# A change to a kernel

A Trainium2 kernel in Tile for eight cores. Each change is traced through the code before it is run; then its result is given, and at the end why.

## The inputs

From the reference program:

~~~python
kernel_name = 'mk_sandwich_d1_jaxref_r8_4f4f7a'
_drawn_inputs = setup_float32
def setup_float32(seed: int=0):
    np.random.seed(seed)
    _w = jnp.asarray
    def _L0_attn_setup():
        import jax, jax.numpy as jnp
        import numpy as np
        B, S, D = (4, 128, 128)
        H, M = (16, 64)
        HD = D // H
        key = jax.random.key(0)
        ks = jax.random.split(key, 8)
        return {'query': jax.random.normal(ks[0], (B, S, D), dtype=jnp.float32), 'w_qkv': jax.random.normal(ks[1], (3 * D, D), dtype=jnp.float32) * D ** (-0.5), 'b_qkv': jax.random.normal(ks[2], (3 * D,), dtype=jnp.float32) * 0.02, 'w_out': jax.random.normal(ks[3], (D, D), dtype=jnp.float32) * D ** (-0.5), 'b_out': jax.random.normal(ks[4], (D,), dtype=jnp.float32) * 0.02, 'freq_q': jax.random.normal(ks[5], (H, M, HD), dtype=jnp.float32), 'freq_k': jax.random.normal(ks[6], (H, M, HD), dtype=jnp.float32), 'freq_v': jax.random.normal(ks[7], (H, M, HD), dtype=jnp.float32)}
    _L0_attn_in = _L0_attn_setup()
    def _L0_ffn_setup():
        import jax, jax.numpy as jnp
        import numpy as np
        B, S, H, F, E, K = (2, 128, 128, 256, 8, 2)
        key = jax.random.key(0)
        ks = jax.random.split(key, 5)
        scale_h = 1.0 / np.sqrt(H)
        scale_f = 1.0 / np.sqrt(F)
        return {'inputs': jax.random.normal(ks[0], (B, S, H), dtype=jnp.float32), 'router_w': jax.random.normal(ks[1], (H, E), dtype=jnp.float32) * scale_h, 'w1': jax.random.normal(ks[2], (E, H, F), dtype=jnp.float32) * scale_h, 'w3': jax.random.normal(ks[3], (E, H, F), dtype=jnp.float32) * scale_h, 'w2': jax.random.normal(ks[4], (E, F, H), dtype=jnp.float32) * scale_f}
    _L0_ffn_in = _L0_ffn_setup()
    _d = {'L0_attn_query': _L0_attn_in['query'], 'L0_attn_w_qkv': _L0_attn_in['w_qkv'], 'L0_attn_b_qkv': _L0_attn_in['b_qkv'], 'L0_attn_w_out': _L0_attn_in['w_out'], 'L0_attn_b_out': _L0_attn_in['b_out'], 'L0_attn_freq_q': _L0_attn_in['freq_q'], 'L0_attn_freq_k': _L0_attn_in['freq_k'], 'L0_attn_freq_v': _L0_attn_in['freq_v'], 'L0_ffn_router_w': _L0_ffn_in['router_w'], 'L0_ffn_w1': _L0_ffn_in['w1'], 'L0_ffn_w3': _L0_ffn_in['w3'], 'L0_ffn_w2': _L0_ffn_in['w2']}
    _x0 = _d['L0_attn_query']
    _d['L0_attn_query'] = jax.random.normal(jax.random.fold_in(jax.random.key(0), 1), (8, 512, 128), dtype=_x0.dtype)
    del _x0
    return _d
def setup_float32(seed=0):
    import zlib
    import numpy as np
    out = dict(_drawn_inputs(seed))
    spreads = {}
    factors = {'L0_attn_b_out': 3.857}
    for name, (base, spread) in spreads.items():
        noise = np.random.default_rng([zlib.crc32(name.encode()), seed]).standard_normal(out[name].shape)
        drawn = base * np.exp(spread * noise) if base else spread * noise
        out[name] = jnp.asarray(drawn.astype(out[name].dtype))
    for name, factor in factors.items():
        out[name] = (out[name] * factor).astype(out[name].dtype)
    return out
def setup_inputs():
    return {k: jnp.asarray(v).astype(jnp.bfloat16) for k, v in setup_float32(0).items()}
~~~

## The kernel

This version passes the check below. Lines that stand in the diff are not repeated here, as marked.

~~~python
import numpy as np
import ml_dtypes
from concourse import mybir
from concourse.libnrt import (
    PhysicalAddress,
    get_dma_mask_from_physical,
    logical_to_physical_core_id,
)
F32 = mybir.dt.float32
BF16 = mybir.dt.bfloat16
ALU = mybir.AluOpType
ACTF = mybir.ActivationFunctionType
AX = mybir.AxisListType
POOL = mybir.EngineType.Pool
SP = mybir.EngineType.SP
S, D, H, M, HD, E, FF = 512, 128, 16, 64, 8, 8, 256
EPS = 1e-5
def input_shard_spec():
    return {"L0_attn_query": (("core_a", "core_b", "hbm"), None, None)}
def _constants():
    t = np.arange(S)
    f = np.arange(M)
# ... lines 23 to 49 stand in the diff
        tc.psum_pool(name="ps", bufs=1) as ps,
    ):
        _n = [0]
# ... lines 53 to 347 stand in the diff
~~~

## The check

Each version is built for the chip and then run in the instruction-level simulator with its race detector on. The run must end, and the outputs must be finite and agree with the reference within bounds. A version can fail by a data race, a semaphore race, a deadlock, NaN or inf, wrong values, a read of memory that it has not written, or a refusal by the build. The simulator fills memory that was never written with NaN and refuses most reads of bytes that still belong to an earlier tile. Tile gives a tile its slot at its first write; tiles of one tag take their slots in the order in which the code first writes them, while other ready work may be reordered; a deadlock over slots is found when the kernel is built. The race detector takes semaphore waits and drains, with what follows from them, as order. Queue order serves between TensorE's matmuls and transposes, except in the row-tile case below; on another engine it does not order a compute instruction's write after an earlier compute instruction's read, whatever the distance. It also counts as data races, when nothing orders them, two engines on one PSUM bank and 32-partition quadrant, reads included; two matmuls from different row tiles of one tiling mode into one bank and quadrant; and two Pool instructions in which different Q7 cores both read or both write the same 16 partitions, the cores being counted from each operand's start partition. A wait on an engine's compute instruction covers its earlier compute instructions. Most reads of SBUF or PSUM bytes last written under another tensor's name are refused, padding included.

## Change 1, to the kernel above

~~~diff
--- before.py
+++ after.py
@@ -23,27 +23,22 @@
     ang = 2.0 * np.pi * ((t[:, None] * f[None, :]) % S) / S
     dft = np.concatenate([np.cos(ang), np.sin(ang)], axis=1)
     dft_p = dft.reshape(128, 4, 128)
-    inv = np.ascontiguousarray(dft_p.transpose(2, 1, 0))
+    inv = np.ascontiguousarray(dft_p.transpose(2, 1, 0)).reshape(128, 512)
     blk = (np.arange(128)[:, None] // HD == np.arange(128)[None, :] // HD).astype(np.float32)
-    ident = np.eye(128)
-    center = np.eye(128) - 1.0 / 128
-    e0 = np.zeros((128, 256))
-    e0[0, 0] = 512.0
-    e0[0, 128] = 1.0
-    c32 = np.concatenate([inv.reshape(128, 512), blk, e0[:, 128:]], axis=1).astype(np.float32)
-    c16 = np.concatenate([ident, center, e0], axis=1).astype(ml_dtypes.bfloat16)
-    d16 = inv.reshape(128, 512).astype(ml_dtypes.bfloat16)
-    return dft_p.reshape(128, 512).astype(np.float32), c32, c16, d16
+    c16 = np.concatenate([np.eye(128), np.eye(128) - 1.0 / 128], axis=1).astype(ml_dtypes.bfloat16)
+    return (dft_p.reshape(128, 512).astype(np.float32), blk, inv.astype(np.float32),
+            inv.astype(ml_dtypes.bfloat16), c16)
 def kernel(tc, ins, outs):
     nc = tc.nc
     V, A, P, PE, SY = nc.vector, nc.scalar, nc.gpsimd, nc.tensor, nc.sync
     x_d = ins["L0_attn_query"]
     out_d = outs[0]
-    np_dft, np_c32, np_c16, np_d16 = _constants()
+    np_dft, np_blk, np_d32, np_d16, np_c16 = _constants()
     dft_d = nc.inline_tensor(np_dft, name="k_dft")
-    c32_d = nc.inline_tensor(np_c32, name="k_c32")
+    blk_d = nc.inline_tensor(np_blk, name="k_blk")
+    d32_d = nc.inline_tensor(np_d32, name="k_d32")
+    d16_d = nc.inline_tensor(np_d16, name="k_d16")
     c16_d = nc.inline_tensor(np_c16, name="k_c16")
-    d16_d = nc.inline_tensor(np_d16, name="k_d16")
     with (
         tc.sbuf_pool(name="sb", bufs=1) as sb,
         tc.sbuf_pool(name="work", bufs=4) as wk,
@@ -53,295 +48,396 @@
         def T(shape, dt=F32, name=None):
             _n[0] += 1
             return sb.tile(list(shape), dt, name=name or f"t{_n[0]}")
-        def PS(tag, bufs=3):
+        def PS(tag):
             _n[0] += 1
-            return ps.tile([128, 512], F32, name=f"p{_n[0]}", tag=tag, bufs=bufs)
-        x = T([128, 4, 128], BF16, "x")
-        SY.dma_start(out=x[:], in_=x_d[0].rearrange("(p c) d -> p c d", c=4))
-        c16 = T([128, 512], BF16, "c16")
-        A.dma_start(out=c16[:], in_=c16_d[:, :])
-        dft = T([128, 4, 128], F32, "dft")
-        SY.dma_start(out=dft[:], in_=dft_d[:, :].rearrange("p (c f) -> p c f", c=4))
-        wq = T([128, 3, 128], BF16, "wq")
-        A.dma_start(out=wq[:], in_=ins["L0_attn_w_qkv"][:, :].rearrange("(j o) d -> o j d", j=3))
-        fr = T([128, 128], BF16, "fr")
-        P.dma_start(out=fr[0:64].rearrange("m (h d) -> m h d", h=H), in_=ins["L0_attn_freq_q"][:, :, :].rearrange("h m d -> m h d"))
-        P.dma_start(out=fr[64:128].rearrange("m (h d) -> m h d", h=H), in_=ins["L0_attn_freq_k"][:, :, :].rearrange("h m d -> m h d"))
-        frv = T([64, 128], BF16, "frv")
-        P.dma_start(out=frv[:].rearrange("m (h d) -> m h d", h=H), in_=ins["L0_attn_freq_v"][:, :, :].rearrange("h m d -> m h d"))
-        wo = T([128, 128], BF16, "wo")
-        SY.dma_start(out=wo[:], in_=ins["L0_attn_w_out"][:, :])
-        rw = T([128, 8], BF16, "rw")
-        SY.dma_start(out=rw[:], in_=ins["L0_ffn_router_w"][:, :])
-        bo = T([128, 1], BF16, "bo")
-        SY.dma_start(out=bo[:], in_=ins["L0_attn_b_out"][:].rearrange("(p a) -> p a", a=1))
-        bq = T([1, 384], BF16, "bq")
-        SY.dma_start(out=bq[:], in_=ins["L0_attn_b_qkv"][:].rearrange("(a p) -> a p", a=1))
-        c32 = T([128, 768], F32, "c32")
-        A.dma_start(out=c32[:], in_=c32_d[:, :])
-        d16 = T([128, 4, 128], BF16, "d16")
-        A.dma_start(out=d16[:], in_=d16_d[:, :].rearrange("p (c f) -> p c f", c=4))
-        w1 = T([128, E, FF], BF16, "w1")
-        w3 = T([128, E, FF], BF16, "w3")
-        w2 = T([128, E, 2, 128], BF16, "w2")
-        SY.dma_start(out=w1[:], in_=ins["L0_ffn_w1"][:, :, :].rearrange("e h f -> h e f"))
-        SY.dma_start(out=w3[:], in_=ins["L0_ffn_w3"][:, :, :].rearrange("e h f -> h e f"))
-        SY.dma_start(out=w2[:], in_=ins["L0_ffn_w2"][:, :, :].rearrange("e (p g) h -> p e g h", g=2))
-        ident, center = c16[:, 0:128], c16[:, 128:256]
-        e512, e1 = c16[0:1, 256:384], c16[0:1, 384:512]
-        d32 = c32[:, 0:512].rearrange("p (c f) -> p c f", c=4)
-        blk = c32[:, 512:640]
-        e1_32 = c32[0:1, 640:768]
-        epst = T([128, 1], F32, "epst")
-        V.memset(epst[:], EPS)
-        mhalf = T([128, 4], F32, "mhalf")
-        P.memset(mhalf[:], -0.5)
-        prod = T([128, 2, 65], F32, "prod")
-        P.memset(prod[:], 0.0)
-        A.preload_act_table_set("natural_log_exp_and_others")
+            return ps.tile([128, 512], F32, name=f"p{_n[0]}", tag=tag, bufs=2)
         recv = T([128, 8, 4, 128], BF16, "recv")
-        s1 = T([128, 4])
-        V.reduce_sum(s1[:], x[:], axis=AX.X)
-        q1 = T([128, 4])
-        junk = T([128, 4, 128], BF16, "junk")
-        for c in range(4):
-            A.activation(junk[:, c], x[:, c], ACTF.Square, accum_out=q1[:, c:c + 1])
-        mean = T([128, 4], F32, "mean")
-        V.tensor_scalar(mean[:], s1[:], 1.0 / 128, None, ALU.mult)
-        nm2 = T([128, 4])
-        V.scalar_tensor_tensor(nm2[:], s1[:], -1.0 / 16384, s1[:], ALU.mult, ALU.mult)
-        var1 = T([128, 4], F32, "var1")
-        V.scalar_tensor_tensor(var1[:], q1[:], 1.0 / 128, nm2[:], ALU.mult, ALU.add)
-        lnv = T([128, 4])
-        A.activation(lnv[:], var1[:], ACTF.Ln, bias=epst[:])
-        r1 = T([128, 4], F32, "r1")
-        A.activation(r1[:], lnv[:], ACTF.Exp, scale=-0.5)
-        xh = T([128, 4, 128], F32, "xh")
-        for c in range(4):
-            V.tensor_scalar(xh[:, c], x[:, c], mean[:, c:c + 1], r1[:, c:c + 1], ALU.subtract, ALU.mult)
-        xf_ps = PS("u")
-        for c in range(4):
-            PE.matmul(xf_ps[:, 0:128], xh[:, c], dft[:, c], start=(c == 0), stop=(c == 3))
-        xf = T([128, 128], F32, "xf")
-        V.tensor_copy(xf[:], xf_ps[:, 0:128])
-        wt_ps = PS("g")
-        for j in range(3):
-            PE.matmul(wt_ps[:, j * 128:(j + 1) * 128], wq[:, j], ident, start=True, stop=True)
-        wt = T([128, 3, 128], F32, "wt")
-        A.copy(wt[:].rearrange("p j d -> p (j d)"), wt_ps[:, 0:384])
-        f_ps = PS("g")
-        PE.matmul(f_ps[:, 0:128], fr[:], ident, start=True, stop=True)
-        PE.matmul(f_ps[:, 128:192], frv[:], ident[0:64, 0:64], start=True, stop=True)
-        ft = T([128, 192], F32, "ft")
-        A.copy(ft[:], f_ps[:, 0:192])
-        gqk = T([128, 64], F32, "gqk")
-        P.tensor_tensor(gqk[:], ft[:, 0:64], ft[:, 64:128], ALU.mult)
-        rwc_ps = PS("g")
-        PE.matmul(rwc_ps[:, 0:8], center, rw[:], start=True, stop=True)
-        rwc_hi = T([128, 8], BF16, "rwc_hi")
-        V.tensor_copy(rwc_hi[:], rwc_ps[:, 0:8])
-        rwc_lo = T([128, 8], BF16, "rwc_lo")
-        V.tensor_tensor(rwc_lo[:], rwc_ps[:, 0:8], rwc_hi[:], ALU.subtract)
-        wo_ps = PS("g")
-        PE.matmul(wo_ps[:, 0:128], wo[:], center, start=True, stop=True)
-        PE.matmul(wo_ps[:, 128:136], wo[:], rwc_hi[:], start=True, stop=False)
-        PE.matmul(wo_ps[:, 128:136], wo[:], rwc_lo[:], start=False, stop=True)
-        PE.matmul(wo_ps[0:1, 144:272], bo[:], center, start=True, stop=True)
-        PE.matmul(wo_ps[0:1, 272:280], bo[:], rwc_hi[:], start=True, stop=False)
-        PE.matmul(wo_ps[0:1, 272:280], bo[:], rwc_lo[:], start=False, stop=True)
-        woc = T([128, 128], BF16, "woc")
-        A.copy(woc[:], wo_ps[:, 0:128])
-        we = T([128, 8], F32, "we")
-        V.tensor_copy(we[:], wo_ps[:, 128:136])
-        boc = T([1, 128], BF16, "boc")
-        A.copy(boc[:], wo_ps[0:1, 144:272])
-        bext = T([1, 8], F32, "bext")
-        V.tensor_copy(bext[:], wo_ps[0:1, 272:280])
-        xt_ps = PS("g")
-        for c in range(4):
-            PE.matmul(xt_ps[:, c * 128:(c + 1) * 128], x[:, c], ident, start=True, stop=True)
-        xt = T([128, 512], BF16, "xt")
-        A.copy(xt[:], xt_ps[:])
-        xz_ps = PS("g")
-        for c in range(4):
-            PE.matmul(xz_ps[:, c * 8:c * 8 + 8], xt[:, c * 128:(c + 1) * 128], rwc_hi[:], start=True, stop=False)
-            PE.matmul(xz_ps[:, c * 8:c * 8 + 8], xt[:, c * 128:(c + 1) * 128], rwc_lo[:], start=False, stop=True)
-        xz = T([128, 4, 8], F32, "xz")
-        V.tensor_copy(xz[:].rearrange("p c e -> p (c e)"), xz_ps[:, 0:32])
-        w2s = T([128, 16], F32, "w2s")
-        w2c = T([128, E, 2, 128], BF16, "w2c")
-        w2f = w2[:].rearrange("p e g h -> p (e g) h")
-        w2cf = w2c[:].rearrange("p e g h -> p (e g) h")
-        for i in range(4):
-            V.reduce_sum(w2s[:, i * 4:i * 4 + 4], w2f[:, i * 4:i * 4 + 4], axis=AX.X)
-        w2mf = T([128, 16], F32, "w2mf")
-        V.tensor_scalar(w2mf[:], w2s[:], 1.0 / 128, None, ALU.mult)
-        for i in range(4):
-            P.tensor_tensor(w2cf[:, i * 4:i * 4 + 4], w2f[:, i * 4:i * 4 + 4],
-                            w2mf[:, i * 4:i * 4 + 4].unsqueeze(2).to_broadcast([128, 4, 128]), ALU.subtract)
-        qkv_ps = {}
-        for j, tag in ((1, "u"), (0, "u"), (2, "u")):
-            t = PS(tag)
-            PE.matmul(t[:, 0:128], bq[:, j * 128:(j + 1) * 128], e512, start=True, stop=False)
-            PE.matmul(t[:, 0:128], wt[:, j], xf[:], start=False, stop=True)
-            qkv_ps[j] = t
-        kg = T([128, 2, 64], F32, "kg")
-        V.tensor_tensor(kg[:], qkv_ps[1][:, 0:128].rearrange("p (r f) -> p r f", r=2),
-                        gqk[:].unsqueeze(1).to_broadcast([128, 2, 64]), ALU.mult)
-        V.tensor_tensor(prod[:, :, 0:64], qkv_ps[0][:, 0:128].rearrange("p (r f) -> p r f", r=2), kg[:], ALU.mult)
-        vf = T([128, 2, 64], F32, "vf")
-        V.tensor_tensor(vf[:], qkv_ps[2][:, 0:128].rearrange("p (r f) -> p r f", r=2),
-                        ft[:, 128:192].unsqueeze(1).to_broadcast([128, 2, 64]), ALU.mult)
-        sc_ps = PS("y", 2)
-        PE.matmul(sc_ps[:, 0:65], blk, prod[:, 0], start=True, stop=False)
-        PE.matmul(sc_ps[:, 0:65], blk, prod[:, 1], start=False, stop=True)
-        nmx = T([128, 1], F32, "nmx")
-        V.reduce_max(nmx[:], sc_ps[:, 0:65], axis=AX.X, negate=True)
-        ex = T([128, 65], F32, "ex")
-        den0 = T([128, 1], F32, "den0")
-        A.activation(ex[:], sc_ps[:, 0:65], ACTF.Exp, bias=nmx[:], accum_out=den0[:])
-        den = T([128, 1], F32, "den")
-        V.scalar_tensor_tensor(den[:], ex[:, 64:65], float(S - M - 1), den0[:], ALU.mult, ALU.add)
-        rden = T([128, 1], F32, "rden")
-        V.reciprocal(rden[:], den[:])
-        o16 = T([128, 2, 64], BF16, "o16")
-        o32 = T([128, 2, 64], F32, "o32")
-        exb = ex[:, 0:64].unsqueeze(1).to_broadcast([128, 2, 64])
-        V.scalar_tensor_tensor(o16[:], exb, rden[:], vf[:], ALU.mult, ALU.mult)
-        V.scalar_tensor_tensor(o32[:], exb, rden[:], vf[:], ALU.mult, ALU.mult)
-        ow_ps = PS("u")
-        PE.matmul(ow_ps[:, 0:128], e1, boc[:], start=True, stop=False)
-        PE.matmul(ow_ps[:, 0:128], o16[:].rearrange("p r f -> p (r f)"), woc[:], start=False, stop=True)
-        oe_ps = PS("u")
-        PE.matmul(oe_ps[:, 0:8], e1_32, bext[:], start=True, stop=False)
-        PE.matmul(oe_ps[:, 0:8], o32[:].rearrange("p r f -> p (r f)"), we[:], start=False, stop=True)
-        ow = T([128, 128], BF16, "ow")
-        V.tensor_copy(ow[:], ow_ps[:, 0:128])
-        oe = T([128, 8], F32, "oe")
-        V.tensor_copy(oe[:], oe_ps[:, 0:8])
-        a_ps = [PS("g"), PS("g")]
-        for c in range(4):
-            PE.matmul(a_ps[c // 2][:, (c % 2) * 128:(c % 2) * 128 + 128], d16[:, c], ow[:], start=True, stop=True)
-        az_ps = PS("y", 2)
-        for c in range(4):
-            PE.matmul(az_ps[:, c * 8:c * 8 + 8], d32[:, c], oe[:], start=True, stop=True)
-        def a_c(c):
-            return a_ps[c // 2][:, (c % 2) * 128:(c % 2) * 128 + 128]
-        qa = T([128, 4], F32, "qa")
-        sxa = T([128, 4], F32, "sxa")
-        for c in range(4):
-            A.activation(junk[:, c], a_c(c), ACTF.Square, accum_out=qa[:, c:c + 1])
-        junk2 = T([128, 4, 128], BF16, "junk2")
-        for c in range(4):
-            V.scalar_tensor_tensor(junk2[:, c], a_c(c), 1.0, x[:, c], ALU.mult, ALU.mult, accum_out=sxa[:, c:c + 1])
-        lna = T([128, 4])
-        A.activation(lna[:], qa[:], ACTF.Ln, bias=epst[:], scale=1.0 / 128)
-        ra = T([128, 4], F32, "ra")
-        A.activation(ra[:], lna[:], ACTF.Exp, scale=-0.5)
-        u_ = T([128, 4])
-        V.tensor_tensor(u_[:], qa[:], ra[:], ALU.mult)
-        w_ = T([128, 4])
-        V.scalar_tensor_tensor(w_[:], sxa[:], 2.0, u_[:], ALU.mult, ALU.add)
-        w2_ = T([128, 4])
-        V.tensor_tensor(w2_[:], w_[:], ra[:], ALU.mult)
-        v2 = T([128, 4])
-        V.scalar_tensor_tensor(v2[:], w2_[:], 1.0 / 128, var1[:], ALU.mult, ALU.add)
-        ln2 = T([128, 4])
-        A.activation(ln2[:], v2[:], ACTF.Ln, bias=epst[:])
-        r2 = T([128, 4], F32, "r2")
-        A.activation(r2[:], ln2[:], ACTF.Exp, scale=-0.5)
-        A.preload_act_table(ACTF.Silu)
-        x1 = T([128, 4, 128], F32, "x1")
-        for c in range(4):
-            V.scalar_tensor_tensor(x1[:, c], a_c(c), ra[:, c:c + 1], x[:, c], ALU.mult, ALU.add)
-        xh2 = T([128, 4, 128], BF16, "xh2")
-        for c in range(4):
-            V.tensor_scalar(xh2[:, c], x1[:, c], mean[:, c:c + 1], r2[:, c:c + 1], ALU.subtract, ALU.mult)
-        xT_ps = PS("g")
-        for c in range(4):
-            PE.matmul(xT_ps[:, c * 128:(c + 1) * 128], xh2[:, c], ident, start=True, stop=True)
-        xT = T([128, 512], BF16, "xT")
-        A.copy(xT[:], xT_ps[:])
-        z = T([128, 4, 8], F32, "z")
-        V.tensor_tensor(z[:], az_ps[:, 0:32].rearrange("p (c e) -> p c e", c=4),
-                        ra[:].unsqueeze(2).to_broadcast([128, 4, 8]), ALU.mult)
-        z2 = T([128, 4, 8], F32, "z2")
-        V.tensor_tensor(z2[:], z[:], xz[:], ALU.add)
-        mx = T([128, 4, 8], F32, "mx")
-        for c in range(4):
-            V.max(mx[:, c], z2[:, c])
-        dz = T([128, 4])
-        V.tensor_tensor(dz[:], mx[:, :, 0], mx[:, :, 1], ALU.subtract)
-        dl = T([128, 4])
-        V.tensor_tensor(dl[:], dz[:], r2[:], ALU.mult)
-        th = T([128, 4])
-        A.activation(th[:], dl[:], ACTF.Tanh, scale=0.5)
-        pa = T([128, 4])
-        pb = T([128, 4])
-        V.tensor_scalar(pa[:], th[:], 0.5, 0.5, ALU.mult, ALU.add)
-        V.tensor_scalar(pb[:], th[:], -0.5, 0.5, ALU.mult, ALU.add)
-        ma = T([128, 4, 8])
-        mb = T([128, 4, 8])
-        V.tensor_tensor(ma[:], z2[:], mx[:, :, 0:1].to_broadcast([128, 4, 8]), ALU.is_equal)
-        V.tensor_tensor(mb[:], z2[:], mx[:, :, 1:2].to_broadcast([128, 4, 8]), ALU.is_equal)
-        ca = T([128, 4, 8])
-        cb = T([128, 4, 8])
-        V.tensor_tensor(ca[:], ma[:], pa[:].unsqueeze(2).to_broadcast([128, 4, 8]), ALU.mult)
-        V.tensor_tensor(cb[:], mb[:], pb[:].unsqueeze(2).to_broadcast([128, 4, 8]), ALU.mult)
-        comb = T([128, 4, 8], BF16, "comb")
-        V.tensor_tensor(comb[:], ca[:], cb[:], ALU.add)
-        xs = T([128, E, 512], BF16, "xs")
-        with tc.collective(replica_groups=[list(range(8))], shared_outs=[recv[:]], sems=2) as cc:
-            for hf in range(2):
-                ts = slice(hf * 256, hf * 256 + 256)
-                y_ps = [PS("y", 2), PS("y", 2)]
-                for e in range(E):
-                    g_ps = PS("g")
-                    for f2 in range(2):
-                        PE.matmul(g_ps[:, f2 * 256:f2 * 256 + 256], w1[:, e, f2::2], xT[:, ts], start=True, stop=True)
-                    sg = wk.tile([128, 512], BF16, name=f"sg{hf}{e}", tag="sg", bufs=8)
-                    A.activation(sg[:], g_ps[:], ACTF.Silu)
-                    cb_ps = PS("u")
-                    for c in range(2):
-                        PE.matmul(cb_ps[:, c * 128:c * 128 + 128],
-                                  comb[:, 2 * hf + c, e:e + 1].to_broadcast([128, 128]), ident, start=True, stop=True)
-                    if hf == 0:
-                        V.tensor_tensor(xs[:, e, ts], cb_ps[:, 0:256], xT[:, ts], ALU.mult)
-                    else:
-                        cbs = wk.tile([128, 256], BF16, name=f"cbs{hf}{e}", tag="cbs", bufs=4)
-                        A.copy(cbs[:], cb_ps[:, 0:256])
-                        P.tensor_tensor(xs[:, e, ts], cbs[:], xT[:, ts], ALU.mult)
-                    u_ps = PS("u")
-                    for f2 in range(2):
-                        PE.matmul(u_ps[:, f2 * 256:f2 * 256 + 256], w3[:, e, f2::2], xs[:, e, ts], start=True, stop=True)
-                    hh = wk.tile([128, 512], BF16, name=f"hh{hf}{e}", tag="hh", bufs=4)
-                    V.tensor_tensor(hh[:], u_ps[:], sg[:], ALU.mult)
-                    for c in range(2):
-                        for f2 in range(2):
-                            PE.matmul(y_ps[c][:, 0:128], hh[:, f2 * 256 + c * 128:f2 * 256 + c * 128 + 128],
-                                      w2c[:, e, f2], start=(e == 0 and f2 == 0), stop=(e == E - 1 and f2 == 1))
-                qy = T([128, 2], F32, f"qy{hf}")
-                for c in range(2):
-                    A.activation(junk[:, c], y_ps[c][:, 0:128], ACTF.Square, accum_out=qy[:, c:c + 1])
-                vy = T([128, 2], F32, f"vy{hf}")
-                V.tensor_scalar(vy[:], qy[:], 1.0 / 128, EPS, ALU.mult, ALU.add)
-                ry = T([128, 2], F32, f"ry{hf}")
-                P.tensor_tensor(ry[:], vy[:], mhalf[:, 0:2], ALU.pow)
-                for c in range(2):
-                    V.scalar_tensor_tensor(recv[:, 0, 2 * hf + c], y_ps[c][:, 0:128], ry[:, c:c + 1],
-                                           x1[:, 2 * hf + c], ALU.mult, ALU.add)
-                half = slice(2 * hf, 2 * hf + 2)
-                for arm in tc.SwitchCoreId([POOL, SP]):
-                    r = arm.logical % 8
-                    base = arm.logical - r
-                    phys = lambda lg: logical_to_physical_core_id(lg, arm.node_id_4, trn_type="TRN2")
-                    if r:
-                        dst = PhysicalAddress.from_phys(phys(base))
-                        cc.remote_dma(recv[:, r, half], recv[:, 0, half], remote_sem=cc.sems[hf],
-                                      pid=dst.pnc, routing_id=dst.rid,
-                                      dma_engine_mask=get_dma_mask_from_physical(phys(arm.logical), phys(base)))
-                    else:
-                        cc.wait_entry_barrier(synchronizes=[recv[:, 1:8, half]])
-                        total = sum(bin(get_dma_mask_from_physical(phys(base + k), phys(base))).count("1") for k in range(1, 8))
-                        cc.wait_inc(cc.sems[hf], total, acquire=[recv[:, 1:8, half]])
-                        SY.dma_start(out=out_d[:, :, :].rearrange("b (p c) d -> p b c d", c=4)[:, :, half], in_=recv[:, :, half])
+        with (
+            tc.manual_schedule(),
+            tc.collective(replica_groups=[list(range(8))], shared_outs=[recv[:]], sems=2) as cc,
+        ):
+            _body(tc, nc, ins, x_d, out_d, dft_d, blk_d, d32_d, d16_d, c16_d, T, PS, wk, recv, cc)
+def _body(tc, nc, ins, x_d, out_d, dft_d, blk_d, d32_d, d16_d, c16_d, T, PS, wk, recv, cc):
+    V, A, P, PE, SY = nc.vector, nc.scalar, nc.gpsimd, nc.tensor, nc.sync
+    x = T([128, 4, 128], BF16, "x")
+    SY.dma_start(out=x[:], in_=x_d[0].rearrange("(p c) d -> p c d", c=4))
+    c16 = T([128, 256], BF16, "c16")
+    SY.dma_start(out=c16[:], in_=c16_d[:, :])
+    wq = T([128, 3, 128], BF16, "wq")
+    SY.dma_start(out=wq[:], in_=ins["L0_attn_w_qkv"][:, :].rearrange("(j o) d -> o j d", j=3))
+    dft = T([128, 4, 128], F32, "dft")
+    SY.dma_start(out=dft[:], in_=dft_d[:, :].rearrange("p (c f) -> p c f", c=4))
+    fr = T([128, 128], BF16, "fr")
+    P.dma_start(out=fr[0:64].rearrange("m (h d) -> m h d", h=H), in_=ins["L0_attn_freq_q"][:, :, :].rearrange("h m d -> m h d"))
+    P.dma_start(out=fr[64:128].rearrange("m (h d) -> m h d", h=H), in_=ins["L0_attn_freq_k"][:, :, :].rearrange("h m d -> m h d"))
+    frv = T([64, 128], BF16, "frv")
+    P.dma_start(out=frv[:].rearrange("m (h d) -> m h d", h=H), in_=ins["L0_attn_freq_v"][:, :, :].rearrange("h m d -> m h d"))
+    wo = T([128, 128], BF16, "wo")
+    SY.dma_start(out=wo[:], in_=ins["L0_attn_w_out"][:, :])
+    rw = T([128, 8], BF16, "rw")
+    SY.dma_start(out=rw[:], in_=ins["L0_ffn_router_w"][:, :])
+    bo = T([128, 1], BF16, "bo")
+    SY.dma_start(out=bo[:], in_=ins["L0_attn_b_out"][:].rearrange("(p a) -> p a", a=1))
+    bq = T([1, 384], BF16, "bq")
+    SY.dma_start(out=bq[:], in_=ins["L0_attn_b_qkv"][:].rearrange("(a p) -> a p", a=1))
+    blk = T([128, 128], F32, "blk")
+    SY.dma_start(out=blk[:], in_=blk_d[:, :])
+    w1 = T([128, E, FF], BF16, "w1")
+    w3 = T([128, E, FF], BF16, "w3")
+    w2 = T([128, E, 2, 128], BF16, "w2")
+    SY.dma_start(out=w2[:], in_=ins["L0_ffn_w2"][:, :, :].rearrange("e (p g) h -> p e g h", g=2))
+    d16 = T([128, 4, 128], BF16, "d16")
+    SY.dma_start(out=d16[:], in_=d16_d[:, :].rearrange("p (c f) -> p c f", c=4))
+    d32 = T([128, 4, 128], F32, "d32")
+    SY.dma_start(out=d32[:], in_=d32_d[:, :].rearrange("p (c f) -> p c f", c=4))
+    SY.dma_start(out=w1[:], in_=ins["L0_ffn_w1"][:, :, :].rearrange("e h f -> h e f"))
+    SY.dma_start(out=w3[:], in_=ins["L0_ffn_w3"][:, :, :].rearrange("e h f -> h e f"))
+    ident, center = c16[:, 0:128], c16[:, 128:256]
+    A.preload_act_table_set("natural_log_exp_and_others")
+    wz = T([128, 512], BF16, "wz")
+    V.memset(wz[:], 0.0)
+    epst = T([128, 1], F32, "epst")
+    V.memset(epst[:], EPS)
+    mhalf = T([128, 4], F32, "mhalf")
+    V.memset(mhalf[:], -0.5)
+    prod = T([128, 2, 65], F32, "prod")
+    V.memset(prod[:], 0.0)
+    e512 = T([1, 128], BF16, "e512")
+    V.memset(e512[:], 0.0)
+    V.memset(e512[:, 0:1], 512.0)
+    e1 = T([1, 128], BF16, "e1")
+    V.memset(e1[:], 0.0)
+    V.memset(e1[:, 0:1], 1.0)
+    e1_32 = T([1, 128], F32, "e1_32")
+    V.memset(e1_32[:], 0.0)
+    V.memset(e1_32[:, 0:1], 1.0)
+    def warm(n, cols=512):
+        t = PS("c")
+        for _ in range(n):
+            PE.matmul(t[:, 0:cols], wz[:, 0:128], wz[:, 0:cols], start=True, stop=True)
+    warm(5)
+    s1 = T([128, 4])
+    V.reduce_sum(s1[:], x[:], axis=AX.X)
+    q1 = T([128, 4])
+    junk = T([128, 4, 128], BF16, "junk")
+    for c in range(3):
+        A.activation(junk[:, c], x[:, c], ACTF.Square, accum_out=q1[:, c:c + 1])
+    V.scalar_tensor_tensor(junk[:, 3], x[:, 3], 1.0, x[:, 3], ALU.mult, ALU.mult, accum_out=q1[:, 3:4])
+    nm2 = T([128, 4])
+    V.scalar_tensor_tensor(nm2[:], s1[:], -1.0 / 16384, s1[:], ALU.mult, ALU.mult)
+    var1 = T([128, 4], F32, "var1")
+    V.scalar_tensor_tensor(var1[:], q1[:], 1.0 / 128, nm2[:], ALU.mult, ALU.add)
+    lnv = T([128, 4])
+    A.activation(lnv[:], var1[:], ACTF.Ln, bias=epst[:])
+    r1 = T([128, 4], F32, "r1")
+    A.activation(r1[:], lnv[:], ACTF.Exp, scale=-0.5)
+    xt_ps = PS("y")
+    for c in range(4):
+        PE.matmul(xt_ps[:, c * 128:(c + 1) * 128], x[:, c], ident, start=True, stop=True)
+    wt_ps = PS("g")
+    for j in range(3):
+        PE.matmul(wt_ps[:, j * 128:(j + 1) * 128], wq[:, j], ident, start=True, stop=True)
+    wtb = T([128, 384], BF16, "wtb")
+    V.tensor_copy(wtb[:], wt_ps[:, 0:384])
+    mean = T([128, 4], F32, "mean")
+    V.tensor_scalar(mean[:], s1[:], 1.0 / 128, None, ALU.mult)
+    xc = T([128, 4, 128], F32, "xc")
+    P.tensor_tensor(xc[:], x[:], mean[:].unsqueeze(2).to_broadcast([128, 4, 128]), ALU.subtract)
+    hident = T([128, 128], BF16, "hident")
+    P.tensor_scalar(hident[:], ident, 0.5, None, ALU.mult)
+    warm(2)
+    wj_ps = PS("g")
+    PE.matmul(wj_ps[:, 0:384], center, wtb[:], start=True, stop=True)
+    xh = T([128, 4, 128], F32, "xh")
+    for c in (0, 1):
+        V.tensor_scalar(xh[:, c], x[:, c], r1[:, c:c + 1], None, ALU.mult)
+    for c in (2, 3):
+        A.activation(xh[:, c], x[:, c], ACTF.Identity, scale=r1[:, c:c + 1])
+    xf_ps = PS("u")
+    for i, c in enumerate((0, 2, 1, 3)):
+        PE.matmul(xf_ps[:, 0:128], xh[:, c], dft[:, c], start=(i == 0), stop=(i == 3))
+    wt = T([128, 384], F32, "wt")
+    A.copy(wt[:], wj_ps[:, 0:384])
+    xt = T([128, 512], BF16, "xt")
+    A.copy(xt[:], xt_ps[:])
+    xf = T([128, 128], F32, "xf")
+    V.tensor_copy(xf[:], xf_ps[:, 0:128])
+    f_ps = PS("g")
+    PE.matmul(f_ps[:, 0:128], fr[:], ident, start=True, stop=True)
+    PE.matmul(f_ps[:, 128:192], frv[:], ident[0:64, 0:64], start=True, stop=True)
+    ft = T([128, 192], F32, "ft")
+    V.tensor_copy(ft[:], f_ps[:, 0:192])
+    gqk = T([128, 64], F32, "gqk")
+    V.tensor_tensor(gqk[:], ft[:, 0:64], ft[:, 64:128], ALU.mult)
+    rwc_ps = PS("y")
+    PE.matmul(rwc_ps[:, 0:8], center, rw[:], start=True, stop=True)
+    rwc_hi = T([128, 8], BF16, "rwc_hi")
+    V.tensor_copy(rwc_hi[:], rwc_ps[:, 0:8])
+    rwc_lo = T([128, 8], BF16, "rwc_lo")
+    V.tensor_tensor(rwc_lo[:], rwc_ps[:, 0:8], rwc_hi[:], ALU.subtract)
+    w2s = T([128, 16], F32, "w2s")
+    w2mf = T([128, 16], F32, "w2mf")
+    w2c = T([128, E, 2, 128], BF16, "w2c")
+    w2f = w2[:].rearrange("p e g h -> p (e g) h")
+    w2cf = w2c[:].rearrange("p e g h -> p (e g) h")
+    def w2sum(a, b):
+        V.reduce_sum(w2s[:, a:b], w2f[:, a:b], axis=AX.X)
+    def w2sub(a, b):
+        V.tensor_scalar(w2mf[:, a:b], w2s[:, a:b], 1.0 / 128, None, ALU.mult)
+        P.tensor_tensor(w2cf[:, a:b], w2f[:, a:b], w2mf[:, a:b].unsqueeze(2).to_broadcast([128, b - a, 128]), ALU.subtract)
+    qkv_ps = {}
+    for j, tag in ((1, "u"), (0, "u"), (2, "g")):
+        t = PS(tag)
+        PE.matmul(t[:, 0:128], bq[:, j * 128:(j + 1) * 128], e512[:], start=True, stop=False)
+        PE.matmul(t[:, 0:128], wt[:, j * 128:(j + 1) * 128], xf[:], start=False, stop=True)
+        qkv_ps[j] = t
+    kg = T([128, 2, 64], F32, "kg")
+    V.tensor_tensor(kg[:], qkv_ps[1][:, 0:128].rearrange("p (r f) -> p r f", r=2),
+                    gqk[:].unsqueeze(1).to_broadcast([128, 2, 64]), ALU.mult)
+    V.tensor_tensor(prod[:, :, 0:64], qkv_ps[0][:, 0:128].rearrange("p (r f) -> p r f", r=2), kg[:], ALU.mult)
+    vf = T([128, 2, 64], F32, "vf")
+    V.tensor_tensor(vf[:], qkv_ps[2][:, 0:128].rearrange("p (r f) -> p r f", r=2),
+                    ft[:, 128:192].unsqueeze(1).to_broadcast([128, 2, 64]), ALU.mult)
+    sc_ps = PS("u")
+    PE.matmul(sc_ps[:, 0:65], blk[:], prod[:, 0], start=True, stop=False)
+    PE.matmul(sc_ps[:, 0:65], blk[:], prod[:, 1], start=False, stop=True)
+    wo_ps = PS("c")
+    PE.matmul(wo_ps[:, 0:128], wo[:], center, start=True, stop=True)
+    PE.matmul(wo_ps[:, 128:136], wo[:], rwc_hi[:], start=True, stop=False)
+    PE.matmul(wo_ps[:, 128:136], wo[:], rwc_lo[:], start=False, stop=True)
+    PE.matmul(wo_ps[0:1, 144:272], bo[:], center, start=True, stop=True)
+    PE.matmul(wo_ps[0:1, 272:280], bo[:], rwc_hi[:], start=True, stop=False)
+    PE.matmul(wo_ps[0:1, 272:280], bo[:], rwc_lo[:], start=False, stop=True)
+    xz_ps = PS("y")
+    for c in range(4):
+        PE.matmul(xz_ps[:, c * 8:c * 8 + 8], xt[:, c * 128:(c + 1) * 128], rwc_hi[:], start=True, stop=False)
+        PE.matmul(xz_ps[:, c * 8:c * 8 + 8], xt[:, c * 128:(c + 1) * 128], rwc_lo[:], start=False, stop=True)
+    nmx = T([128, 1], F32, "nmx")
+    V.reduce_max(nmx[:], sc_ps[:, 0:65], axis=AX.X, negate=True)
+    ex = T([128, 65], F32, "ex")
+    den0 = T([128, 1], F32, "den0")
+    woc = T([128, 128], BF16, "woc")
+    boc = T([1, 128], BF16, "boc")
+    A.copy(woc[:], wo_ps[:, 0:128])
+    A.copy(boc[:], wo_ps[0:1, 144:272])
+    A.activation(ex[:], sc_ps[:, 0:65], ACTF.Exp, bias=nmx[:], accum_out=den0[:])
+    we = T([128, 8], F32, "we")
+    V.tensor_copy(we[:], wo_ps[:, 128:136])
+    bext = T([1, 8], F32, "bext")
+    V.tensor_copy(bext[:], wo_ps[0:1, 272:280])
+    den = T([128, 1], F32, "den")
+    V.scalar_tensor_tensor(den[:], ex[:, 64:65], float(S - M - 1), den0[:], ALU.mult, ALU.add)
+    rden = T([128, 1], F32, "rden")
+    V.reciprocal(rden[:], den[:])
+    o16 = T([128, 2, 64], BF16, "o16")
+    o32 = T([128, 2, 64], F32, "o32")
+    exb = ex[:, 0:64].unsqueeze(1).to_broadcast([128, 2, 64])
+    V.scalar_tensor_tensor(o16[:], exb, rden[:], vf[:], ALU.mult, ALU.mult)
+    V.scalar_tensor_tensor(o32[:], exb, rden[:], vf[:], ALU.mult, ALU.mult)
+    ow_ps = PS("u")
+    PE.matmul(ow_ps[:, 0:128], e1[:], boc[:], start=True, stop=False)
+    PE.matmul(ow_ps[:, 0:128], o16[:].rearrange("p r f -> p (r f)"), woc[:], start=False, stop=True)
+    oe_ps = PS("u")
+    PE.matmul(oe_ps[:, 0:8], e1_32[:], bext[:], start=True, stop=False)
+    PE.matmul(oe_ps[:, 0:8], o32[:].rearrange("p r f -> p (r f)"), we[:], start=False, stop=True)
+    ow = T([128, 128], BF16, "ow")
+    V.tensor_copy(ow[:], ow_ps[:, 0:128])
+    oe = T([128, 8], F32, "oe")
+    V.tensor_copy(oe[:], oe_ps[:, 0:8])
+    xz = T([128, 4, 8], F32, "xz")
+    V.tensor_copy(xz[:].rearrange("p c e -> p (c e)"), xz_ps[:, 0:32])
+    a_ps = [PS("y"), PS("y")]
+    for c in range(4):
+        PE.matmul(a_ps[c // 2][:, (c % 2) * 128:(c % 2) * 128 + 128], d16[:, c], ow[:], start=True, stop=True)
+    az_ps = PS("u")
+    for c in range(4):
+        PE.matmul(az_ps[:, c * 8:c * 8 + 8], d32[:, c], oe[:], start=True, stop=True)
+    def a_c(c):
+        return a_ps[c // 2][:, (c % 2) * 128:(c % 2) * 128 + 128]
+    vp1 = T([128, 4], F32, "vp1")
+    V.tensor_scalar(vp1[:], var1[:], 1.0, None, ALU.add)
+    qa = T([128, 4], F32, "qa")
+    sxa = T([128, 4], F32, "sxa")
+    for c in range(4):
+        A.activation(junk[:, c], a_c(c), ACTF.Square, accum_out=qa[:, c:c + 1])
+    junk2 = T([128, 4, 128], BF16, "junk2")
+    for c in range(4):
+        V.scalar_tensor_tensor(junk2[:, c], a_c(c), 1.0 / 64, x[:, c], ALU.mult, ALU.mult, accum_out=sxa[:, c:c + 1])
+    lna = T([128, 4])
+    A.activation(lna[:], qa[:], ACTF.Ln, bias=epst[:], scale=1.0 / 128)
+    ra = T([128, 4], F32, "ra")
+    A.activation(ra[:], lna[:], ACTF.Exp, scale=-0.5)
+    t1 = T([128, 4])
+    V.scalar_tensor_tensor(t1[:], ra[:], -EPS, sxa[:], ALU.mult, ALU.add)
+    t2 = T([128, 4])
+    V.tensor_tensor(t2[:], t1[:], ra[:], ALU.mult)
+    v2 = T([128, 4])
+    V.tensor_tensor(v2[:], t2[:], vp1[:], ALU.add)
+    ln2 = T([128, 4])
+    A.activation(ln2[:], v2[:], ACTF.Ln, bias=epst[:])
+    r2 = T([128, 4], F32, "r2")
+    A.activation(r2[:], ln2[:], ACTF.Exp, scale=-0.5)
+    A.preload_act_table(ACTF.Silu)
+    warm(6)
+    x1c = T([128, 4, 128], BF16, "x1c")
+    dg = T([128, 4, 128], BF16, "dg")
+    xT = T([128, 512], BF16, "xT")
+    def residual(c):
+        V.scalar_tensor_tensor(x1c[:, c], a_c(c), ra[:, c:c + 1], xc[:, c], ALU.mult, ALU.add)
+    def diag(c):
+        V.tensor_scalar(dg[:, c], ident, r2[:, c:c + 1], None, ALU.mult)
+    def transpose(cs, tag):
+        t = PS(tag)
+        for i, c in enumerate(cs):
+            PE.matmul(t[:, i * 128:(i + 1) * 128], x1c[:, c], dg[:, c], start=True, stop=True)
+        return t
+    residual(0)
+    residual(1)
+    diag(0)
+    diag(1)
+    xtA = transpose((0, 1), "g")
+    z = T([128, 4, 8], F32, "z")
+    V.tensor_tensor(z[:], az_ps[:, 0:32].rearrange("p (c e) -> p c e", c=4),
+                    ra[:].unsqueeze(2).to_broadcast([128, 4, 8]), ALU.mult)
+    V.tensor_copy(xT[:, 0:256], xtA[:, 0:256])
+    z2 = T([128, 4, 8], F32, "z2")
+    V.tensor_tensor(z2[:], z[:], xz[:], ALU.add)
+    mx = T([128, 4, 8], F32, "mx")
+    for c in range(4):
+        V.max(mx[:, c], z2[:, c])
+    sm = T([128, 4])
+    V.tensor_tensor(sm[:], mx[:, :, 0], mx[:, :, 1], ALU.add)
+    dd = T([128, 4, 8])
+    V.scalar_tensor_tensor(dd[:], z2[:], 2.0, sm[:].unsqueeze(2).to_broadcast([128, 4, 8]), ALU.mult, ALU.subtract)
+    dr = T([128, 4, 8])
+    V.tensor_tensor(dr[:], dd[:], r2[:].unsqueeze(2).to_broadcast([128, 4, 8]), ALU.mult)
+    sel = T([128, 4, 8])
+    V.tensor_tensor(sel[:], z2[:], mx[:, :, 1:2].to_broadcast([128, 4, 8]), ALU.is_ge)
+    th = T([128, 4, 8])
+    comb = T([128, 4, 8], BF16, "comb")
+    xs = T([128, E, 512], BF16, "xs")
+    sgs, hhs, cbps = {}, {}, {}
+    y_ps = {}
+    def G(i):
+        hf, e = divmod(i, E)
+        g_ps = PS("g")
+        for f2 in range(2):
+            PE.matmul(g_ps[:, f2 * 256:f2 * 256 + 256], w1[:, e, f2::2], xT[:, hf * 256:hf * 256 + 256], start=True, stop=True)
+        sgs[i] = wk.tile([128, 512], BF16, name=f"sg{i}", tag="sg", bufs=12)
+        A.activation(sgs[i][:], g_ps[:], ACTF.Silu)
+    def CB(p):
+        hf, q = divmod(p, 4)
+        t = PS("c")
+        for k in range(2):
+            for c in range(2):
+                PE.matmul(t[:, k * 256 + c * 128:k * 256 + c * 128 + 128],
+                          comb[:, 2 * hf + c, 2 * q + k:2 * q + k + 1].to_broadcast([128, 128]), hident[:], start=True, stop=True)
+        cbps[p] = t
+    def XS(p, direct=False):
+        hf, q = divmod(p, 4)
+        src = cbps.pop(p)[:]
+        if not direct:
+            cbs = wk.tile([128, 512], BF16, name=f"cbs{p}", tag="cbs", bufs=3)
+            A.copy(cbs[:], src)
+            src = cbs[:]
+        o = xs[:, 2 * q:2 * q + 2, hf * 256:hf * 256 + 256]
+        (V if direct else P).tensor_tensor(o, src.rearrange("p (e t) -> p e t", e=2),
+                                           xT[:, hf * 256:hf * 256 + 256].unsqueeze(1).to_broadcast([128, 2, 256]), ALU.mult)
+    def U(i):
+        hf, e = divmod(i, E)
+        u_ps = PS("u")
+        for f2 in range(2):
+            PE.matmul(u_ps[:, f2 * 256:f2 * 256 + 256], w3[:, e, f2::2], xs[:, e, hf * 256:hf * 256 + 256], start=True, stop=True)
+        hhs[i] = wk.tile([128, 512], BF16, name=f"hh{i}", tag="hh", bufs=4)
+        V.tensor_tensor(hhs[i][:], u_ps[:], sgs.pop(i)[:], ALU.mult)
+    def W(i):
+        hf, e = divmod(i, E)
+        if e == 0:
+            y = PS("y")
+            PE.matmul(y[:, 0:256], wz[:, 0:128], wz[:, 0:256], start=True, stop=False)
+            y_ps[hf] = [y[:, 0:128], y[:, 128:256]]
+        hh = hhs.pop(i)
+        for c in range(2):
+            for f2 in range(2):
+                PE.matmul(y_ps[hf][c], hh[:, f2 * 256 + c * 128:f2 * 256 + c * 128 + 128],
+                          w2c[:, e, f2], start=False, stop=(e == E - 1 and f2 == 1 and c == 1))
+    x1 = T([128, 4, 128], F32, "x1")
+    def addmean(c):
+        P.tensor_scalar(x1[:, c], x1c[:, c], mean[:, c:c + 1], None, ALU.add)
+    qy = [T([128, 2], F32, f"qy{h}") for h in range(2)]
+    ry = [T([128, 2], F32, f"ry{h}") for h in range(2)]
+    def squares(hf):
+        for c in range(2):
+            A.activation(junk[:, c], y_ps[hf][c], ACTF.Square, accum_out=qy[hf][:, c:c + 1])
+    def rstd_pow(hf):
+        vy = T([128, 2], F32, f"vy{hf}")
+        V.tensor_scalar(vy[:], qy[hf][:], 1.0 / 128, EPS, ALU.mult, ALU.add)
+        P.tensor_tensor(ry[hf][:], vy[:], mhalf[:, 0:2], ALU.pow)
+    def rstd_act(hf):
+        ly = T([128, 2], F32, f"ly{hf}")
+        A.activation(ly[:], qy[hf][:], ACTF.Ln, bias=epst[:], scale=1.0 / 128)
+        A.activation(ry[hf][:], ly[:], ACTF.Exp, scale=-0.5)
+    def output(hf, c):
+        V.scalar_tensor_tensor(recv[:, 0, 2 * hf + c], y_ps[hf][c], ry[hf][:, c:c + 1],
+                               x1[:, 2 * hf + c], ALU.mult, ALU.add)
+    def gather(hf):
+        half = slice(2 * hf, 2 * hf + 2)
+        for arm in tc.SwitchCoreId([POOL, SP]):
+            r = arm.logical % 8
+            base = arm.logical - r
+            phys = lambda lg: logical_to_physical_core_id(lg, arm.node_id_4, trn_type="TRN2")
+            if r:
+                dst = PhysicalAddress.from_phys(phys(base))
+                cc.remote_dma(recv[:, r, half], recv[:, 0, half], remote_sem=cc.sems[hf],
+                              pid=dst.pnc, routing_id=dst.rid,
+                              dma_engine_mask=get_dma_mask_from_physical(phys(arm.logical), phys(base)))
+            else:
+                cc.wait_entry_barrier(synchronizes=[recv[:, 1:8, half]])
+                total = sum(bin(get_dma_mask_from_physical(phys(base + k), phys(base))).count("1") for k in range(1, 8))
+                cc.wait_inc(cc.sems[hf], total, acquire=[recv[:, 1:8, half]])
+                SY.dma_start(out=out_d[:, :, :].rearrange("b (p c) d -> p b c d", c=4)[:, :, half], in_=recv[:, :, half])
+    G(0)
+    A.activation(th[:], dr[:], ACTF.Tanh, scale=0.5)
+    V.scalar_tensor_tensor(comb[:], th[:], 1.0, sel[:], ALU.add, ALU.mult)
+    for a in range(0, 16, 4):
+        w2sum(a, a + 4)
+        w2sub(a, a + 4)
+    G(1)
+    G(2)
+    CB(0)
+    XS(0, direct=True)
+    CB(1)
+    XS(1)
+    for i in range(16):
+        if i + 3 < 16:
+            G(i + 3)
+        if i % 2 == 0 and i // 2 + 2 < 8:
+            CB(i // 2 + 2)
+            XS(i // 2 + 2)
+        U(i)
+        if i == 0:
+            residual(2)
+            residual(3)
+            diag(2)
+            diag(3)
+            xtB = transpose((2, 3), "g")
+            A.copy(xT[:, 256:512], xtB[:, 0:256])
+        if i:
+            W(i - 1)
+        if i in (2, 3, 4, 5):
+            addmean(i - 2)
+        if i == 9:
+            squares(0)
+            rstd_pow(0)
+        if i == 11:
+            output(0, 0)
+            output(0, 1)
+        if i == 13:
+            gather(0)
+            A.preload_act_table_set("natural_log_exp_and_others")
+    W(15)
+    squares(1)
+    rstd_act(1)
+    output(1, 0)
+    output(1, 1)
+    gather(1)
~~~

### Trace

1. The hunks, in diff order.
 - `_constants` drops `c32` and the `e0` rows and returns `dft`, `blk`, `inv` twice and a 256-column `c16`.
 - `PS` loses its argument; every PSUM tag has `bufs=2`. The tags are "c", "y", "g", "u".
 - `recv` is allocated first; `tc.manual_schedule()` and the collective now wrap the whole body.
 - `e512`, `e1`, `e1_32`, `wz` and `hident` are made on chip. `warm` adds matmuls on tag "c".
 - Centering moves from `xh` to the weights (`wj_ps`).
 - The variance formula, residual, transpose, routing weights, expert loop and `y` accumulation are rewritten. `gather` is called at i=13 and at the end.

2. Constants and first writes. `e512[:]` is zeroed and then column 0 is set to 512, as `e0[0, 0] = 512.0` did; `e1` and `e1_32` get 1.0 likewise. The partition is 0 in each, so the K=1 matmuls with `bq`, `boc` and `bext` have matching rows. `wz` is filled over all 512 columns before `warm(5)`. `w1` and `w3` are created early, but their DMAs precede `G(0)`. `hident` and `xc` are written by Pool from SBUF operands only, both before their readers in the code. `prod` column 64 stays zero from the memset.

3. PSUM space. Four tags with two one-bank slots make 8 banks, exactly the PSUM that the Trainium skill's PSUM page gives (8 banks of 2 KiB). No ninth tag appears.

4. Can manual order lock over slots? Each tag by hand:
 - "u": xf 0, j=1 1, j=0 0, sc 1, ow 0, oe 1, az 0, U(0) 1, U(1) 0. The copy to `xf` precedes j=0, `kg` precedes sc, `prod` precedes ow, the Exp precedes oe, the copy to `ow` precedes az, and `z` precedes U(1).
 - "g": wt 0, wj 1, f 0, j=2 1, xtA 0, G(0) 1, G(1) 0, G(2) 1, G(3) 0, xtB 1, G(4) 0. `V.tensor_copy(xT[:, 0:256]...)` is written before G(1); each Silu directly follows its matmuls.
 - "y": xt 0, rwc 1, xz 0, a0 1, a1 0, W(0) 1, W(8) 0. Is a1 still needed when W(8) starts? `residual(3)` runs at i=0 and W(8) at i=9. a0's last reader is `residual(1)`, before G(0).
 - "c": warm 0, warm 1, wo 0, warm(6) 1, CB(0) 0, CB(1) 1, CB(2) 0. `XS(0, direct=True)` precedes CB(2).
 Every release comes from an instruction earlier in the code, so no engine waits for one of its own later instructions.

5. The expert loop. Before it: G(0..2), CB/XS 0 and 1. At i=0: G(3), CB(2), XS(2), U(0), then the second half of `xT`. The first reader of that half is XS(4) at i=4, then G(8) at i=5. Middle trip i=8: G(11), XS(6), U(8) on pair 4, which XS(4) wrote at i=4, then W(7). At i=10 XS(7) is written; U(14) is the first to need it. G(15) falls at i=12, before the table preload at i=13. Last trip: U(15), W(14), and W(15) after the loop. `sg` has at most four live tiles against 12, `hh` two against 4. `cbs` has 3 slots, and the copies and Pool reads alternate in order.

6. Accumulation in `y`. Would two halves in one bank clear each other's bits? `PE.matmul(y[:, 0:256], wz..., start=True` sets the bits of all 256 columns with zeros; all later matmuls have `start=False`. The Trainium skill's PSUM page says such a matmul adds where the bit is set. 32 matmuls per half-pair add correctly. Only c=1 has `stop=True`; the same page says the last flag has no observable effect on hardware. In `wo_ps`, each hi/lo pair finishes before the next `start=True`.

7. Bank sharing between engines. `a_ps` is read by ScalarE squares and VectorE products, `wo_ps` by `A.copy` and `V.tensor_copy`. Tile serializes pairs of engines in a bank of one tensor. At i=9 `squares(0)` reads bank slot 1 of "y" while W(8) writes slot 0, a different bank.

8. Centering algebra. `wtb[d, j o]` is W transposed, exact in bf16; `center` holds 127/128 and -1/128, both exact. `wj = center @ W^T`, so W applied to x·r1 with the centering in the weights equals W applied to (x-mean)·r1. The sum over c in order 0, 2, 1, 3 pairs `xh[:, c]` with `dft[:, c]`. Equal values.

9. Variance. `sxa` has factor 1/64 = 2/128, and `a` is centered by `woc`, so Σax equals Σa·xc. The term ra²·qa/128 is 1 - EPS·ra². The code gives `(ra*-EPS + sxa)*ra + var1 + 1`, which is that. `x1c = a*ra + x - mean`; matmul with `diag(r2)` gives `x1c[t,d]*r2[t]` transposed. The bf16 rounding of r2 is at most about 0.4 % on a token's scale, and the FFN output is normalized afterwards. `addmean` restores the mean; bf16 in `x1c` costs one more output-sized rounding.

10. Routing. For the maximum, `2*z2 - sm` is m1-m2; for the second, m2-m1. `(tanh(0.5*dr)+1)*sel` is twice the weight, and `hident` brings 0.5. `sel` uses `is_ge` m2 and selects the top two. The logits remain fp32, so no expert flips.

11. Operands. Pool touches only SBUF, `ident`, `x`, `cbs`, `w2`, `x1c`, `vy` among it. Direct XS on VectorE has one PSUM input. `junk[:, 3]` and `q1[:, 3:4]` on VectorE are disjoint from ScalarE's columns. All compute operands start at partition 0, so Pool cores match and the quadrants agree.

12. Collective. `cc.sems[hf]` is separate per half; `recv[:, 0, half]` is written by `output` before `gather`. No Pool compute follows `gather(0)`: the last XS is at i=10, and half 1 uses `rstd_act`. SP on core 0 waits for peers who send without needing core 0's later work; what they send in half 0 is their own i=11 outputs. The barrier and acquire calls are those of the earlier code. `manual_schedule` itself is not described in the printed lines; all the code order found is producer first.

13. Weighing: nothing followed to a failure. The riskiest new access is the two-half accumulation in one "y" bank, closed by the zero matmul over `y[:, 0:256]`; next is W(8)'s slot, closed by `residual(3)` at i=0. The forecast is a pass, with remaining doubt on the added bf16 roundings and the manual schedule.

Verdict before the run: it passes the check (chance of passing: 80 in 100).

### Result

The version passed the check.

## Why change 1 passed

A near version deadlocked:

~~~text
concourse.bass_interp.DeadlockException: Deadlock detected!
Tile p146_613 (needed by I-615, InstMatmult from kernel.py::360) is waiting for a slot of tag 'y' of pool 'ps' (bufs=2); all of that tag's slots are held by p124_463, p125_464.
If the tiles on a line above must be live at the same time, raise bufs= for their tag or give some of them another tag.
Core 0, ins I-616, InstMatmult from kernel.py::360 deadlocked waiting for instruction I-615, InstMatmult from kernel.py::360 to start in instruction I-616
Core 0, ins I-617, InstMatmult from kernel.py::360 deadlocked waiting for instruction I-616, InstMatmult from kernel.py::360 to start in instruction I-617
[cut]
~~~

From that version to this one:

~~~diff
--- before.py
+++ after.py
@@ -354,10 +354,12 @@
         hf, e = divmod(i, E)
         if e == 0:
-            y_ps[hf] = [PS("y"), PS("y")]
+            y = PS("y")
+            PE.matmul(y[:, 0:256], wz[:, 0:128], wz[:, 0:256], start=True, stop=False)
+            y_ps[hf] = [y[:, 0:128], y[:, 128:256]]
         hh = hhs.pop(i)
         for c in range(2):
             for f2 in range(2):
-                PE.matmul(y_ps[hf][c][:, 0:128], hh[:, f2 * 256 + c * 128:f2 * 256 + c * 128 + 128],
-                          w2c[:, e, f2], start=(e == 0 and f2 == 0), stop=(e == E - 1 and f2 == 1))
+                PE.matmul(y_ps[hf][c], hh[:, f2 * 256 + c * 128:f2 * 256 + c * 128 + 128],
+                          w2c[:, e, f2], start=False, stop=(e == E - 1 and f2 == 1 and c == 1))
     x1 = T([128, 4, 128], F32, "x1")
     def addmean(c):
@@ -367,5 +369,5 @@
     def squares(hf):
         for c in range(2):
-            A.activation(junk[:, c], y_ps[hf][c][:, 0:128], ACTF.Square, accum_out=qy[hf][:, c:c + 1])
+            A.activation(junk[:, c], y_ps[hf][c], ACTF.Square, accum_out=qy[hf][:, c:c + 1])
     def rstd_pow(hf):
         vy = T([128, 2], F32, f"vy{hf}")
@@ -377,5 +379,5 @@
         A.activation(ry[hf][:], ly[:], ACTF.Exp, scale=-0.5)
     def output(hf, c):
-        V.scalar_tensor_tensor(recv[:, 0, 2 * hf + c], y_ps[hf][c][:, 0:128], ry[hf][:, c:c + 1],
+        V.scalar_tensor_tensor(recv[:, 0, 2 * hf + c], y_ps[hf][c], ry[hf][:, c:c + 1],
                                x1[:, 2 * hf + c], ALU.mult, ALU.add)
     def gather(hf):
~~~

The place most easily broken is tag "y", which has two one-bank slots because `PS` fixes `bufs=2`. At i=9, `W(8)` asks for the second half's tile while W(8)'s own code still precedes `squares(0)`, and `output(0, 0)` comes only at i=11. So the first half's sums must stay live while the second half starts.

In the near version `y_ps[hf] = [PS("y"), PS("y")]` took two slots per half. Half 0 then held both, and the first matmul of half 1 waited for a slot that only later code would free. The message says so: `p146_613` needs a slot of tag 'y', all held by `p124_463, p125_464`. The counter `_n` numbers the `T` and `PS` calls in code order: 124 and 125 fall to `W(0)` at i=1 and 146 to `W(8)` at i=9, so the two holders are the half-0 pair. The next matmuls, I-616 and I-617, are stuck behind I-615.

Here one `y = PS("y")` per half holds both 128-column groups: half 0 keeps one slot, and half 1 takes the one left by `a_ps[1]`, last read by `residual(3)` at i=0. Sharing a bank is sound because `PE.matmul(y[:, 0:256], wz[:, 0:128], wz[:, 0:256], start=True, stop=False)` starts the bank once with zeros and every later matmul has `start=False`. By the Trainium skill's PSUM page, a second starting matmul would clear the other group's written bits. The slot rule comes from the message, the bit rule from that page.

On a chip. No chip run of this version is shown, and a pass in the simulator leaves that open.

The trace in hindsight. Steps 4 and 6 decided it: one "y" slot per half, and one starting zero matmul for both groups.

The count in step 6, "32 matmuls per half-pair", holds for the pair of column groups of one half: 8 experts × 2 × 2 gives 32, 16 per column group.

Step 12 holds: after `gather(0)` at i=13 the code has no Pool compute, since the last XS is at i=10 and `rstd_act` runs on ScalarE.

Step 13 placed the accumulation above the slot; the near version's fault was the slot, which step 4 had closed. Step 12 left `manual_schedule` open; the pass settles that it builds here, and that the bf16 roundings fit the bounds in the simulator.

To carry over. When a hand-ordered loop starts one half's PSUM accumulators before the previous half's are read, count the live tiles of that tag against its `bufs`; if two groups that are open at once are then packed in one bank and quadrant, check that only one matmul starts that bank.
